# Destination of the elementwise products in the expert dot-product stage, in a fused window-attention and product-key expert kernel

A Trainium2 kernel in raw Bass, reviewed for correctness before it was run.

## The reference

~~~python
import numpy as np
import jax
import jax.numpy as jnp
def _softmax(x, axis=-1):
    return jax.nn.softmax(x, axis=axis)
def _gelu(x):
    return jax.nn.gelu(x, approximate=True)
def _silu(x):
    return jax.nn.silu(x)
def _sigmoid(x):
    return jax.nn.sigmoid(x)
def _layernorm(x, axis=-1, eps=1e-05):
    m = jnp.mean(x, axis=axis, keepdims=True)
    v = jnp.var(x, axis=axis, keepdims=True)
    return (x - m) / jnp.sqrt(v + eps)
def _scatter_add(tgt, idx, src, axis=0):
    return tgt.at[idx].add(src)
def _segment_sum(src, seg, n):
    return jax.ops.segment_sum(src, seg, n)
kernel_name = 'mk_seq_preln_d1_jaxref_r4_1765f0'
def setup_inputs(seed: int=0):
    np.random.seed(seed)
    _w = jnp.asarray
    def _L0_attn_setup():
        import jax, jax.numpy as jnp
        import numpy as np
        H = 256
        W_CTX = 2
        def _local_attention(x, Wq, bq, Wk, bk, Wv, bv):
            B, S, Hd = x.shape
            Q = x @ Wq + bq
            K = x @ Wk + bk
            V = x @ Wv + bv
            w = W_CTX
            win = 2 * w + 1
            idx = jnp.arange(S)[:, None] + jnp.arange(-w, w + 1)[None, :]
            valid = (idx >= 0) & (idx < S)
            idx_c = jnp.clip(idx, 0, S - 1)
            Kw = K[:, idx_c]
            Vw = V[:, idx_c]
            scores = jnp.einsum('bsh,bswh->bsw', Q, Kw) / jnp.sqrt(jnp.float32(Hd))
            scores = jnp.where(valid[None], scores, -jnp.inf)
            probs = jax.nn.softmax(scores, axis=-1)
            return jnp.einsum('bsw,bswh->bsh', probs, Vw)
        key = jax.random.key(seed)
        ks = jax.random.split(key, 7)
        B, S = (4, 512)
        sd = 1.0 / np.sqrt(H)
        inp = {'sequence_output': jax.random.normal(ks[0], (B, S, H), dtype=jnp.float32), 'Wq': jax.random.uniform(ks[1], (H, H), jnp.float32, -sd, sd), 'bq': jax.random.uniform(ks[2], (H,), jnp.float32, -sd, sd), 'Wk': jax.random.uniform(ks[3], (H, H), jnp.float32, -sd, sd), 'bk': jax.random.uniform(ks[4], (H,), jnp.float32, -sd, sd), 'Wv': jax.random.uniform(ks[5], (H, H), jnp.float32, -sd, sd), 'bv': jax.random.uniform(ks[6], (H,), jnp.float32, -sd, sd)}
        return inp
    _L0_attn_in = _L0_attn_setup()
    def _L0_ffn_setup():
        import jax, jax.numpy as jnp
        import numpy as np
        B, S, H = (2, 256, 256)
        KD, NH, K = (128, 8, 8)
        NE = 16384
        NK = 64
        EPS = 1e-05
        key = jax.random.key(seed)
        ks = jax.random.split(key, 5)
        inputs = jax.random.normal(ks[0], (B, S, H), jnp.float32)
        bn_gamma = jnp.ones((H,), jnp.float32)
        bn_beta = jnp.zeros((H,), jnp.float32)
        w_q = jax.random.normal(ks[1], (2 * NH * KD, H), jnp.float32) * (1.0 / np.sqrt(H))
        keys_p = jax.random.normal(ks[2], (NH, NK, 2, KD), jnp.float32) * 0.02
        lim = float(np.sqrt(6.0 / (NE + H)))
        down = jax.random.uniform(ks[3], (NE, H), jnp.float32, -lim, lim)
        up = jax.random.uniform(ks[4], (NE, H), jnp.float32, -lim, lim)
        return {'inputs': inputs, 'bn_gamma': bn_gamma, 'bn_beta': bn_beta, 'w_q': w_q, 'keys_p': keys_p, 'down': down, 'up': up}
    _L0_ffn_in = _L0_ffn_setup()
    _d = {'L0_attn_sequence_output': _L0_attn_in['sequence_output'], 'L0_attn_Wq': _L0_attn_in['Wq'], 'L0_attn_bq': _L0_attn_in['bq'], 'L0_attn_Wk': _L0_attn_in['Wk'], 'L0_attn_bk': _L0_attn_in['bk'], 'L0_attn_Wv': _L0_attn_in['Wv'], 'L0_attn_bv': _L0_attn_in['bv'], 'L0_ffn_bn_gamma': _L0_ffn_in['bn_gamma'], 'L0_ffn_bn_beta': _L0_ffn_in['bn_beta'], 'L0_ffn_w_q': _L0_ffn_in['w_q'], 'L0_ffn_keys_p': _L0_ffn_in['keys_p'], 'L0_ffn_down': _L0_ffn_in['down'], 'L0_ffn_up': _L0_ffn_in['up']}
    _x0 = _d['L0_attn_sequence_output']
    _d['L0_attn_sequence_output'] = jax.random.normal(jax.random.fold_in(jax.random.key(seed), 1), (2, 4096, 256), dtype=_x0.dtype)
    del _x0
    return _d
def reference(L0_attn_sequence_output, L0_attn_Wq, L0_attn_bq, L0_attn_Wk, L0_attn_bk, L0_attn_Wv, L0_attn_bv, L0_ffn_bn_gamma, L0_ffn_bn_beta, L0_ffn_w_q, L0_ffn_keys_p, L0_ffn_down, L0_ffn_up):
    def _L0_attn_ref(sequence_output, Wq, bq, Wk, bk, Wv, bv):
        import jax, jax.numpy as jnp
        import numpy as np
        H = 256
        W_CTX = 2
        def _local_attention(x, Wq, bq, Wk, bk, Wv, bv):
            B, S, Hd = x.shape
            Q = x @ Wq + bq
            K = x @ Wk + bk
            V = x @ Wv + bv
            w = W_CTX
            win = 2 * w + 1
            idx = jnp.arange(S)[:, None] + jnp.arange(-w, w + 1)[None, :]
            valid = (idx >= 0) & (idx < S)
            idx_c = jnp.clip(idx, 0, S - 1)
            Kw = K[:, idx_c]
            Vw = V[:, idx_c]
            scores = jnp.einsum('bsh,bswh->bsw', Q, Kw) / jnp.sqrt(jnp.float32(Hd))
            scores = jnp.where(valid[None], scores, -jnp.inf)
            probs = jax.nn.softmax(scores, axis=-1)
            return jnp.einsum('bsw,bswh->bsh', probs, Vw)
        return _local_attention(sequence_output, Wq, bq, Wk, bk, Wv, bv)
    def _L0_ffn_ref(inputs, bn_gamma, bn_beta, w_q, keys_p, down, up):
        import jax, jax.numpy as jnp
        import numpy as np
        B, S, H = (2, 256, 256)
        KD, NH, K = (128, 8, 8)
        NE = 16384
        NK = 64
        EPS = 1e-05
        b, s, d = inputs.shape
        x = inputs.reshape(b * s, d)
        mean = x.mean(axis=0)
        var = x.var(axis=0)
        xn = (x - mean) * jax.lax.rsqrt(var + EPS) * bn_gamma + bn_beta
        xn = xn.reshape(b, s, d)
        q = (xn @ w_q.T).reshape(b, s, 2, NH, KD).transpose(2, 0, 1, 3, 4)
        sim = jnp.einsum('pbnhd,hkpd->pbnhk', q, keys_p)
        scores, idx = jax.lax.top_k(sim, K)
        all_scores = (scores[0][..., :, None] + scores[1][..., None, :]).reshape(b, s, NH, K * K)
        all_idx = (idx[0][..., :, None] * NK + idx[1][..., None, :]).reshape(b, s, NH, K * K)
        sc, pk = jax.lax.top_k(all_scores, K)
        indices = jnp.take_along_axis(all_idx, pk, axis=-1)
        wd = down[indices]
        hmid = jnp.einsum('bnd,bnhkd->bnhk', inputs, wd)
        hmid = jax.nn.sigmoid(sc) * jax.nn.gelu(hmid, approximate=False)
        wu = up[indices]
        return jnp.einsum('bnhk,bnhkd->bnd', hmid, wu)
    x = L0_attn_sequence_output
    x = x + _L0_attn_ref(_layernorm(x, axis=-1), L0_attn_Wq, L0_attn_bq, L0_attn_Wk, L0_attn_bk, L0_attn_Wv, L0_attn_bv)
    x = x + _L0_ffn_ref(_layernorm(x, axis=-1), L0_ffn_bn_gamma, L0_ffn_bn_beta, L0_ffn_w_q, L0_ffn_keys_p, L0_ffn_down, L0_ffn_up)
    return x
_drawn_inputs = setup_inputs
def setup_inputs(seed=0):
    import zlib
    import numpy as np
    out = dict(_drawn_inputs(seed))
    spreads = {'L0_ffn_bn_gamma': (1.0, 0.6), 'L0_ffn_bn_beta': (0.0, 0.8)}
    factors = {'L0_attn_bq': 8.0,
     'L0_attn_bk': 8.0,
     'L0_ffn_w_q': 8.0,
     'L0_ffn_keys_p': 8.0,
     'L0_ffn_down': 8.0,
     'L0_ffn_up': 8.0}
    for name, (base, spread) in spreads.items():
        noise = np.random.default_rng([zlib.crc32(name.encode()), seed]).standard_normal(out[name].shape)
        drawn = base * np.exp(spread * noise) if base else spread * noise
        out[name] = jnp.asarray(drawn.astype(out[name].dtype))
    for name, factor in factors.items():
        out[name] = (out[name] * factor).astype(out[name].dtype)
    return out
~~~

## The kernel before

This version failed with a data race:

~~~text
RaceCondition: Single-core race (core 0)
WRITE(prod) without proper synchronization with prior op WRITE(prod) which is DVE instruction #845, but this WRITE is only synchronized with DVE instructions through #844.
Prior Instruction I-4308 : DVE TENSOR_TENSOR_REDUCE wait:S[rows_in0]>=128 out=[dt.float32@prod_set:[[1024, 128], [1, 256]], dt.float32@hid0_set:[[64, 128], [1, 1]]] in=[dt.float32@rows_set:[[32768, 128], [1, 256]], dt.float32@bank3_set:[[512, 128], [1, 256]], 0, 1] isa_opcode=174 verify=True op_name=TENSOR_TENSOR_REDUCE rd1_en=True subdim=0 shape=CustomDveShape.TTSS imm2=0.0 row=1 perf_max=0 stateful=False 
Current Instruction I-4312 : DVE TENSOR_TENSOR_REDUCE out=[dt.float32@prod_set:[[1024, 128], [1, 256]], dt.float32@hid0_set+4:[[64, 128], [1, 1]]] in=[dt.float32@rows_set+2048:[[32768, 128], [1, 256]], dt.float32@bank3_set:[[512, 128], [1, 256]], 0, 1] isa_opcode=174 verify=True op_name=TENSOR_TENSOR_REDUCE rd1_en=True subdim=0 shape=CustomDveShape.TTSS imm2=0.0 row=1 perf_max=0 stateful=False 
~~~

~~~python
import concourse.bass as bass
from concourse import mybir
from contextlib import ExitStack
def window_attention_peer_kernel(
    nc: bass.Bass,
    x: bass.AP,
    wq: bass.AP,
    bq: bass.AP,
    wk: bass.AP,
    bk: bass.AP,
    wv: bass.AP,
    bv: bass.AP,
    gamma: bass.AP,
    beta: bass.AP,
    w_query: bass.AP,
    keys_t: bass.AP,
    table: bass.AP,
    out: bass.AP,
):
    f32 = mybir.dt.float32
    u32 = mybir.dt.uint32
    ALU = mybir.AluOpType
    ACT = mybir.ActivationFunctionType
    AX = mybir.AxisListType
    P = 128
    NB, S, H = x.shape
    HC = H // P
    W = 2
    QS = P - 2 * W
    STEPS = (S - P) // QS + 1
    assert (STEPS - 1) * QS + P == S
    SCALE = float(H) ** -0.5
    EPS = 1e-5
    FAR = -1.0e30
    NH = 8
    K = 8
    NK = keys_t.shape[2]
    UNITS = 2 * NH
    TOKENS = NB * S
    TILES = TOKENS // P
    ctx = ExitStack()
    with ctx:
        def sb(name, shape, dt=f32):
            return ctx.enter_context(nc.sbuf_tensor(name, shape, dt))
        def sem(name):
            return ctx.enter_context(nc.semaphore(name))
        x_s = x.rearrange("b s d -> s b d")
        x2_d = nc.dram_tensor("x2_scratch", (NB, S, H), f32, kind="Internal").ap()
        ln2_d = nc.dram_tensor("ln2_scratch", (NB, S, H), f32, kind="Internal").ap()
        x2_s = x2_d.rearrange("b s d -> s b d")
        ln2_s = ln2_d.rearrange("b s d -> s b d")
        x2_t = x2_d.rearrange("b s d -> (b s) d")
        ln2_t = ln2_d.rearrange("b s d -> (b s) d")
        out_t = out.rearrange("b s d -> (b s) d")
        ident = sb("ident", [P, P])
        band = sb("band", [P, P])
        valid = sb("valid", [P, 3])
        iota8 = sb("iota8", [P, K])
        ones_row = sb("ones_row", [1, P])
        wq_sb = sb("wq_sb", [P, HC, H])
        wk_sb = sb("wk_sb", [P, HC, H])
        wv_sb = sb("wv_sb", [P, HC, H])
        bq_sb = sb("bq_sb", [P, HC])
        bk_sb = sb("bk_sb", [P, HC])
        bv_sb = sb("bv_sb", [P, H])
        gamma_sb = sb("gamma_sb", [P, HC])
        beta_sb = sb("beta_sb", [P, HC])
        fold = sb("fold", [P, HC, UNITS * NK])
        fold_n = sb("fold_n", [P, HC, UNITS * NK])
        fold_b = sb("fold_b", [1, UNITS * NK])
        rows = sb("rows", [P, NH, K, 2 * H])
        flat = rows[:, :, :, :].rearrange("p a b c -> p (a b c)")
        spot = [0]
        def shared(*dims):
            n = 1
            for d in dims:
                n *= d
            v = flat[:, spot[0]:spot[0] + n]
            spot[0] += n
            assert spot[0] <= NH * K * 2 * H
            names = "abcd"[:len(dims)]
            if len(dims) == 1:
                return v
            return v.rearrange(f"p ({' '.join(names)}) -> p {' '.join(names)}",
                               **{c: d for c, d in zip(names, dims)})
        wquery_sb = shared(UNITS, H)
        keys_sb = shared(UNITS, NK)
        xa = [shared(NB, H) for _ in range(2)]
        xr = [shared(NB, H) for _ in range(2)]
        ln = shared(NB, H)
        lnT = shared(HC, NB, P)
        qT = shared(HC, NB * P)
        kT = shared(HC, NB * P)
        v_sb = [shared(NB, H) for _ in range(2)]
        sm = shared(NB, P)
        pr = shared(NB, P)
        prT = shared(NB, P)
        x2 = [shared(NB, H) for _ in range(2)]
        ln2 = [shared(NB, H) for _ in range(2)]
        sq = shared(NB, H)
        acc = shared(3, 2, NB * H)
        bst = sb("bst", [P, 4, 6])
        mv = sb("mv", [P, 4, 2])
        veps = sb("veps", [P, 4])
        lnv = sb("lnv", [P, 4])
        y0 = sb("y0", [P, 4])
        y2 = sb("y2", [P, 4])
        y3 = sb("y3", [P, 4])
        y4 = sb("y4", [P, 4])
        rstd = sb("rstd", [P, 4])
        nmax = sb("nmax", [P, NB])
        rsum = [sb(f"rsum{i}", [P, NB]) for i in range(2)]
        rcp = sb("rcp", [P, NB])
        bs = sb("bs", [P, 12, HC])
        lnb = [sb(f"lnb{i}", [P, H]) for i in range(2)]
        xres = [sb(f"xres{i}", [P, H]) for i in range(2)]
        lnbT = sb("lnbT", [P, HC, P])
        top = sb("top", [P, UNITS, K])
        topi = sb("topi", [P, UNITS, K], u32)
        pair = sb("pair", [P, NH, K * K])
        best = sb("best", [P, NH, K])
        besti = sb("besti", [P, NH * K], u32)
        pos = sb("pos", [P, 2, NH * K], u32)
        hot = sb("hot", [P, 2, NH * K, K])
        hotv = sb("hotv", [P, 2, NH * K, K])
        part = sb("part", [P, 2, NH * K])
        idx = [sb(f"idx{i}", [P, NH * K], u32) for i in range(2)]
        sig = [sb(f"sig{i}", [P, NH * K]) for i in range(2)]
        hid = [sb(f"hid{i}", [P, NH * K]) for i in range(2)]
        erf = [sb(f"erf{i}", [P, NH * K]) for i in range(2)]
        gel = [sb(f"gel{i}", [P, NH * K]) for i in range(2)]
        coef = [sb(f"coef{i}", [P, NH * K]) for i in range(2)]
        diag = [sb(f"diag{i}", [P, K, P]) for i in range(2)]
        prod = sb("prod", [P, 4, H])
        outb = [sb(f"outb{i}", [P, H]) for i in range(2)]
        bank = [ctx.enter_context(nc.psum_tensor(f"bank{i}", [P, 512], f32)) for i in range(8)]
        ps_t = bank[0][:, :].rearrange("p (c b t) -> p c b t", c=HC, b=NB)
        ps_q = bank[1][:, :].rearrange("p (m t) -> p m t", m=HC)
        ps_k = bank[2][:, :].rearrange("p (m t) -> p m t", m=HC)
        ps_v = bank[3][:, :].rearrange("p (b d) -> p b d", b=NB)
        ps_s = bank[4][:, 0:NB * P].rearrange("p (b t) -> p b t", b=NB)
        ps_pt = bank[5][:, 0:NB * P].rearrange("p (b t) -> p b t", b=NB)
        ps_o = bank[6][:, :].rearrange("p (b d) -> p b d", b=NB)
        ps_f = bank[7]
        ps_st = bank[7][:, 0:4].rearrange("p (s c) -> p s c", s=2)
        ps_bt = bank[0][:, 0:HC * P].rearrange("p (c t) -> p c t", c=HC)
        ps_sim = [bank[1], bank[2]]
        ps_ln = [bank[3][:, 0:H], bank[6][:, 0:H]]
        ps_y = [bank[4][:, 0:H], bank[5][:, 0:H]]
        weights_in = sem("weights_in")
        fold_in = sem("fold_in")
        xa_in = [sem(f"xa_in{i}") for i in range(2)]
        xr_in = [sem(f"xr_in{i}") for i in range(2)]
        x2_out = [sem(f"x2_out{i}") for i in range(2)]
        ln2_out = [sem(f"ln2_out{i}") for i in range(2)]
        lnb_in = [sem(f"lnb_in{i}") for i in range(2)]
        xres_in = [sem(f"xres_in{i}") for i in range(2)]
        rows_in = [sem(f"rows_in{h}") for h in range(NH)]
        out_done = [sem(f"out_done{i}") for i in range(2)]
        const_step = sem("const_step")
        const_ready = sem("const_ready")
        mv_set = sem("mv_set")
        bn_seen = sem("bn_seen")
        mv_ready = sem("mv_ready")
        veps_ready = sem("veps_ready")
        lnv_ready = sem("lnv_ready")
        seed_ready = sem("seed_ready")
        newton = sem("newton")
        rcp_ready = sem("rcp_ready")
        x2_ready = sem("x2_ready")
        ln_ready = sem("ln_ready")
        ln2_ready = sem("ln2_ready")
        v_ready = sem("v_ready")
        masked = sem("masked")
        nmax_ready = sem("nmax_ready")
        q_ready = sem("q_ready")
        k_ready = sem("k_ready")
        prT_ready = sem("prT_ready")
        lnT_ready = sem("lnT_ready")
        p_ready = sem("p_ready")
        t_done = sem("t_done")
        q_done = sem("q_done")
        k_done = sem("k_done")
        v_done = sem("v_done")
        pt_done = sem("pt_done")
        s_done = sem("s_done")
        o_done = sem("o_done")
        sq_ready = sem("sq_ready")
        stats_added = sem("stats_added")
        fold_done = sem("fold_done")
        fold_copied = sem("fold_copied")
        stat_done = sem("stat_done")
        bs_step = sem("bs_step")
        bs_veps = sem("bs_veps")
        bs_lnv = sem("bs_lnv")
        bs_seed = sem("bs_seed")
        shift_ready = sem("shift_ready")
        fold_n_ready = sem("fold_n_ready")
        shift_done = sem("shift_done")
        fold_b_ready = sem("fold_b_ready")
        bt_done = sem("bt_done")
        lnbT_ready = sem("lnbT_ready")
        psln_ready = sem("psln_ready")
        sim_done = sem("sim_done")
        top_ready = sem("top_ready")
        topi_ready = sem("topi_ready")
        pair_ready = sem("pair_ready")
        best_ready = sem("best_ready")
        besti_ready = sem("besti_ready")
        pos_ready = sem("pos_ready")
        hot_ready = sem("hot_ready")
        hotv_ready = sem("hotv_ready")
        part_ready = sem("part_ready")
        idx_ready = sem("idx_ready")
        sig_ready = sem("sig_ready")
        hid_ready = sem("hid_ready")
        erf_ready = sem("erf_ready")
        gel_ready = sem("gel_ready")
        coef_ready = sem("coef_ready")
        diag_ready = sem("diag_ready")
        rows_used = sem("rows_used")
        outb_ready = sem("outb_ready")
        block = ctx.enter_context(nc.Block())
        def known(i):
            return isinstance(i, int)
        def is_step(i):
            return not known(i) or 0 <= i < STEPS
        def is_tile(t):
            return not known(t) or 0 <= t < TILES
        def wait(eng, s, value):
            if not known(value) or value > 0:
                eng.wait_ge(s, value)
        def wait_apart(eng, s, value):
            if not known(value) or value > 0:
                eng.wait_ge(s, value)
                eng.nop(nofuse=True)
        def rounds(eng, first, last, body, regular_from, regular_to):
            for i in range(first, regular_from):
                body(i // 2, i % 2)
            with eng.Fori(regular_from // 2, (regular_to + 1) // 2) as half:
                body(half, 0)
                body(half, 1)
            for i in range(regular_to + 1, last + 1):
                body(i // 2, i % 2)
        A_FROM, A_TO = 4, 29
        B_FROM, B_TO = 4, 61
        @block.sync
        def _(sp):
            for dst, src in ((wq_sb, wq), (wk_sb, wk), (wv_sb, wv)):
                sp.dma_start(dst[:, :, :], src.rearrange("(c p) n -> p c n", p=P)).then_inc(weights_in, 16)
            sp.dma_start(bv_sb[:, :], bv.rearrange("(a n) -> a n", a=1).broadcast_to([P, H])).then_inc(weights_in, 16)
            for dst, src in ((bq_sb, bq), (bk_sb, bk), (gamma_sb, gamma), (beta_sb, beta)):
                sp.dma_start(dst[:, :], src.rearrange("(c p) -> p c", p=P),
                             allow_slow_non_contiguous=True).then_inc(weights_in, 16)
            def attention(half, par):
                i = 2 * half + par
                if is_step(i + 2):
                    wait(sp, ln_ready, i + 1)
                    sp.dma_start(xa[par], x_s[bass.ds(QS * (i + 2), P), :, :]).then_inc(xa_in[par], 16)
                if is_step(i - 1):
                    wait(sp, x2_ready, i - 2)
                    sp.dma_start(xr[1 - par], x_s[bass.ds(QS * (i - 1), P), :, :]).then_inc(xr_in[1 - par], 16)
                if is_step(i - 2):
                    n = i - 2
                    lo = 0 if known(n) and n == 0 else W
                    hi = P if known(n) and n == STEPS - 1 else P - W
                    wait(sp, x2_ready, n + 1)
                    sp.dma_start(x2_s[bass.ds(QS * n + lo, hi - lo), :, :], x2[par][lo:hi]).then_inc(x2_out[par], 16)
                    wait(sp, ln2_ready, n + 1)
                    sp.dma_start(ln2_s[bass.ds(QS * n + lo, hi - lo), :, :], ln2[par][lo:hi]).then_inc(ln2_out[par], 16)
            for i in (-2, -1):
                attention(i // 2, i % 2)
                if i == -2:
                    sp.dma_start(wquery_sb, w_query.rearrange("(u p) n -> p u n", p=P)).then_inc(fold_in, 16)
                    sp.dma_start(keys_sb, keys_t).then_inc(fold_in, 16)
            rounds(sp, 0, STEPS + 1, attention, A_FROM, A_TO)
            for par in range(2):
                n = (STEPS + 1 - par) // 2
                sp.wait_ge(x2_out[par], 16 * n)
                sp.wait_ge(ln2_out[par], 16 * n)
            def experts(half, par):
                t = 2 * half + par
                if is_tile(t + 1):
                    wait(sp, bt_done, t)
                    wait(sp, psln_ready, t)
                    sp.dma_start(lnb[1 - par][:, :], ln2_t[bass.ds(P * (t + 1), P), :]).then_inc(lnb_in[1 - par], 16)
                if is_tile(t):
                    wait(sp, outb_ready, t - 1)
                    sp.dma_start(xres[par][:, :], x2_t[bass.ds(P * t, P), :]).then_inc(xres_in[par], 16)
                if is_tile(t - 1):
                    wait(sp, outb_ready, t)
                    sp.dma_start(out_t[bass.ds(P * (t - 1), P), :], outb[1 - par][:, :]).then_inc(out_done[1 - par], 16)
            rounds(sp, -1, TILES, experts, B_FROM, B_TO)
            for par in range(2):
                sp.wait_ge(out_done[par], 16 * TILES // 2)
        @block.gpsimd
        def _(pool):
            g = nc.gpsimd
            g.memset(ident[:, :], 0.0).then_inc(const_step, 1)
            g.memset(band[:, :], 0.0).then_inc(const_step, 1)
            g.memset(valid[:, :], 1.0).then_inc(const_step, 1)
            g.memset(ones_row[:, :], 1.0).then_inc(const_step, 1)
            g.iota(iota8[:, :], [[1, K]], base=0, channel_multiplier=0,
                   allow_small_or_imprecise_dtypes=True).then_inc(const_step, 1)
            pool.wait_ge(const_step, 5)
            g.affine_select(out=ident[:, :], in_=ident[:, :], compare_op=ALU.not_equal, fill=1.0,
                            base=0, pattern=[[-1, P]], channel_multiplier=1).then_inc(const_step, 1)
            g.affine_select(out=band[:, :], in_=band[:, :], compare_op=ALU.is_ge, fill=FAR,
                            base=W, pattern=[[-1, P]], channel_multiplier=1).then_inc(const_step, 1)
            g.affine_select(out=valid[:, 0:2], in_=valid[:, 0:2], compare_op=ALU.is_ge, fill=0.0,
                            base=P - W - 1, pattern=[[0, 2]], channel_multiplier=-1).then_inc(const_step, 1)
            pool.wait_ge(const_step, 8)
            g.affine_select(out=band[:, :], in_=band[:, :], compare_op=ALU.is_ge, fill=FAR,
                            base=W, pattern=[[1, P]], channel_multiplier=-1).then_inc(const_step, 1)
            g.affine_select(out=valid[:, 1:3], in_=valid[:, 1:3], compare_op=ALU.is_ge, fill=0.0,
                            base=-W, pattern=[[0, 2]], channel_multiplier=1).then_inc(const_step, 1)
            pool.wait_ge(const_step, 10)
            g.memset(rcp[:, :], 1.0).then_inc(const_ready, 1)
            def batch_sums(half, par):
                n = 2 * half + par
                kind = 0 if known(n) and n == 0 else 2 if known(n) and n == STEPS - 1 else 1
                first = kind != 1 or (known(n) and n == 1)
                l2 = ln2[par].rearrange("p b d -> p (b d)")
                wait(pool, ln2_ready, n + 1)
                if first:
                    g.tensor_copy(acc[:, kind, 0, :], l2).then_inc(stats_added, 1)
                    g.tensor_tensor(acc[:, kind, 1, :], l2, l2, ALU.mult).then_inc(stats_added, 1)
                else:
                    wait(pool, stats_added, 2 * n)
                    g.tensor_tensor(sq.rearrange("p b d -> p (b d)"), l2, l2, ALU.mult).then_inc(sq_ready, 1)
                    g.tensor_tensor(acc[:, kind, 0, :], acc[:, kind, 0, :], l2, ALU.add).then_inc(stats_added, 1)
                    wait(pool, sq_ready, n - 1)
                    g.tensor_tensor(acc[:, kind, 1, :], acc[:, kind, 1, :],
                                    sq.rearrange("p b d -> p (b d)"), ALU.add).then_inc(stats_added, 1)
            rounds(pool, 0, STEPS - 1, batch_sums, 4, 31)
            def gather(half, par):
                t = 2 * half + par
                wait_apart(pool, idx_ready, t + 1)
                for h in range(NH):
                    wait_apart(pool, rows_used, NH * (t - 1) + h + 1)
                    for k in range(K):
                        g.indirect_dma_start(
                            out=rows[:, h, k, :], out_offset=None, in_=table,
                            in_offset=bass.IndirectOffsetOnAxis(ap=idx[par][:, K * h + k:K * h + k + 1], axis=0),
                        ).then_inc(rows_in[h], 16)
            rounds(pool, 0, TILES - 1, gather, 4, 63)
        @block.tensor
        def _(pe):
            mm = nc.tensor.matmul
            pe.wait_ge(const_ready, 1)
            pe.wait_ge(fold_in, 32)
            for n in range(4):
                c, u0 = n // 2, NH * (n % 2)
                pe.wait_ge(fold_copied, n) if n else None
                for u in range(u0, u0 + NH):
                    last = mm(ps_f[:, (u - u0) * NK:(u - u0 + 1) * NK], wquery_sb[:, u, c * P:(c + 1) * P],
                              keys_sb[:, u, :], start=True, stop=True)
                last.then_inc(fold_done, 1)
            pe.wait_ge(weights_in, 16 * 8)
            def transposes(n):
                wait(pe, ln_ready, n + 1)
                for c in range(HC):
                    for b in range(NB):
                        last = nc.tensor.transpose(ps_t[:, c, b, :], ln[:, b, c * P:(c + 1) * P], ident[:, :])
                last.then_inc(t_done, 1)
            def attention(half, par):
                i = 2 * half + par
                if is_step(i):
                    wait(pe, lnT_ready, i + 1)
                    for ps, w, freed, done in ((ps_q, wq_sb, q_ready, q_done), (ps_k, wk_sb, k_ready, k_done)):
                        wait(pe, freed, i)
                        for m in range(HC):
                            for c in range(HC):
                                last = mm(ps[:, m, :], w[:, c, m * P:(m + 1) * P],
                                          lnT[:, c, :, :].rearrange("p b t -> p (b t)"),
                                          start=(c == 0), stop=(c == HC - 1))
                        last.then_inc(done, 1)
                    wait(pe, v_ready, i)
                    for b in range(NB):
                        for c in range(HC):
                            last = mm(ps_v[:, b, :], lnT[:, c, b, :], wv_sb[:, c, :], start=(c == 0), stop=(c == HC - 1))
                    last.then_inc(v_done, 1)
                if is_step(i - 1):
                    wait(pe, prT_ready, i - 1)
                    wait(pe, p_ready, i)
                    for b in range(NB):
                        last = nc.tensor.transpose(ps_pt[:, b, :], pr[:, b, :], ident[:, :])
                    last.then_inc(pt_done, 1)
                if is_step(i + 1):
                    transposes(i + 1)
                if is_step(i):
                    wait(pe, q_ready, i + 1)
                    wait(pe, k_ready, i + 1)
                    for b in range(NB):
                        for c in range(HC):
                            last = mm(ps_s[:, b, :], qT[:, c, b * P:(b + 1) * P], kT[:, c, b * P:(b + 1) * P],
                                      start=(c == 0), stop=(c == HC - 1))
                    last.then_inc(s_done, 1)
                if is_step(i - 1):
                    wait(pe, prT_ready, i)
                    wait(pe, v_ready, i)
                    wait(pe, x2_ready, i - 1)
                    for b in range(NB):
                        last = mm(ps_o[:, b, :], prT[:, b, :], v_sb[1 - par][:, b, :], start=True, stop=True)
                    last.then_inc(o_done, 1)
            rounds(pe, -1, STEPS, attention, 4, 31)
            pe.wait_ge(stats_added, 2 * STEPS)
            pe.wait_ge(fold_copied, 4)
            for s in range(2):
                for c in range(HC):
                    parts = [(kind, b) for kind in range(3) for b in range(NB)]
                    for n, (kind, b) in enumerate(parts):
                        lo = b * H + c * P
                        last = mm(ps_st[:, s, c:c + 1], acc[:, kind, s, lo:lo + P], valid[:, kind:kind + 1],
                                  start=(n == 0), stop=(n == len(parts) - 1))
            last.then_inc(stat_done, 1)
            pe.wait_ge(shift_ready, 1)
            for n in range(2):
                for c in range(HC):
                    last = mm(ps_sim[n][0:1, :], bs[:, 10, c:c + 1], fold[:, c, n * 512:(n + 1) * 512],
                              start=(c == 0), stop=(c == HC - 1))
            last.then_inc(shift_done, 1)
            pe.wait_ge(fold_b_ready, 1)
            pe.wait_ge(fold_n_ready, 1)
            def add_experts(t, par, h):
                wait(pe, diag_ready, NH * t + h + 1)
                for k in range(K):
                    last = mm(ps_y[par], diag[h % 2][:, k, :], rows[:, h, k, H:2 * H],
                              start=(h == 0 and k == 0), stop=(h == NH - 1 and k == K - 1))
                last.then_inc(rows_used, 1)
            def experts(half, par):
                t = 2 * half + par
                if is_tile(t + 1):
                    wait(pe, lnbT_ready, t + 1)
                    wait(pe, lnb_in[1 - par], 16 * (half + 1 + par))
                    for c in range(HC):
                        last = nc.tensor.transpose(ps_bt[:, c, :], lnb[1 - par][:, c * P:(c + 1) * P], ident[:, :])
                    last.then_inc(bt_done, 1)
                if is_tile(t - 1):
                    add_experts(t - 1, 1 - par, NH - 1)
                if is_tile(t + 1):
                    wait(pe, lnbT_ready, t + 2)
                    wait(pe, topi_ready, UNITS * (t + 1))
                    for n in range(2):
                        cols = slice(n * 512, (n + 1) * 512)
                        for c in range(HC):
                            mm(ps_sim[n][:, :], lnbT[:, c, :], fold_n[:, c, cols], start=(c == 0), stop=False)
                        last = mm(ps_sim[n][:, :], ones_row[:, :], fold_b[:, cols], start=False, stop=True)
                    last.then_inc(sim_done, 1)
                if is_tile(t):
                    wait(pe, outb_ready, t - 1)
                    for h in range(NH - 1):
                        add_experts(t, par, h)
            rounds(pe, -1, TILES, experts, B_FROM, B_TO)
        @block.scalar
        def _(act):
            a = nc.scalar.activation
            act.wait_ge(weights_in, 16 * 8)
            for n in range(4):
                c, u0 = n // 2, NH * (n % 2)
                act.wait_ge(fold_done, n + 1)
                a(fold[:, c, u0 * NK:(u0 + NH) * NK], ps_f[:, :], ACT.Copy).then_inc(fold_copied, 1)
            def attention(half, par):
                i = 2 * half + par
                if is_step(i):
                    wait(act, q_done, i + 1)
                    for m in range(HC):
                        last = a(qT[:, m, :], ps_q[:, m, :], ACT.Identity, bias=bq_sb[:, m:m + 1])
                    last.then_inc(q_ready, 1)
                wait(act, veps_ready, i + 2)
                a(lnv[:, :], veps[:, :], ACT.Ln).then_inc(lnv_ready, 1)
                wait(act, lnv_ready, i + 2)
                a(y0[:, :], lnv[:, :], ACT.Exp, scale=-0.5).then_inc(seed_ready, 1)
                if is_step(i):
                    wait(act, k_done, i + 1)
                    for m in range(HC):
                        last = a(kT[:, m, :], ps_k[:, m, :], ACT.Identity, bias=bk_sb[:, m:m + 1])
                    last.then_inc(k_ready, 1)
                if is_step(i - 1):
                    wait(act, pt_done, i)
                    a(prT, ps_pt, ACT.Copy).then_inc(prT_ready, 1)
                if is_step(i + 1):
                    wait(act, t_done, i + 2)
                    a(lnT, ps_t, ACT.Copy).then_inc(lnT_ready, 1)
                if is_step(i):
                    wait(act, nmax_ready, i + 1)
                    for b in range(NB):
                        last = a(pr[:, b, :], sm[:, b, :], ACT.Exp, bias=nmax[:, b:b + 1],
                                 accum_out=rsum[par][:, b:b + 1])
                    last.then_inc(p_ready, 1)
            rounds(act, -1, STEPS + 1, attention, 4, 31)
            act.wait_ge(bs_veps, 1)
            a(bs[:, 4, :], bs[:, 3, :], ACT.Ln).then_inc(bs_lnv, 1)
            act.wait_ge(bs_lnv, 1)
            a(bs[:, 5, :], bs[:, 4, :], ACT.Exp, scale=-0.5).then_inc(bs_seed, 1)
            act.wait_ge(shift_done, 1)
            for n in range(2):
                last = a(fold_b[:, n * 512:(n + 1) * 512], ps_sim[n][0:1, :], ACT.Copy)
            last.then_inc(fold_b_ready, 1)
            def spread(t, par, h):
                wait(act, rows_used, NH * t + h - 1)
                wait(act, coef_ready, NH * t + h + 1)
                for k in range(K):
                    last = a(diag[h % 2][:, k, :], ident[:, :], ACT.Copy, scale=coef[par][:, K * h + k:K * h + k + 1])
                last.then_inc(diag_ready, 1)
            def experts(half, par):
                t = 2 * half + par
                if is_tile(t + 1):
                    wait(act, bt_done, t + 2)
                    a(lnbT[:, :, :], ps_bt, ACT.Copy).then_inc(lnbT_ready, 1)
                    wait(act, hid_ready, NH * t)
                    wait(act, lnb_in[1 - par], 16 * (half + 1 + par))
                    a(ps_ln[1 - par], lnb[1 - par][:, :], ACT.Copy).then_inc(psln_ready, 1)
                if is_tile(t - 1):
                    spread(t - 1, 1 - par, NH - 1)
                if is_tile(t):
                    for h in range(NH):
                        wait(act, hid_ready, NH * t + h + 1)
                        cols = slice(K * h, K * (h + 1))
                        a(erf[par][:, cols], hid[par][:, cols], ACT.Erf, scale=0.5 ** 0.5).then_inc(erf_ready, 1)
                        if h:
                            spread(t, par, h - 1)
                        if h == 4 and is_tile(t + 1):
                            wait(act, best_ready, NH * (t + 2))
                            a(sig[1 - par][:, :], best[:, :, :].rearrange("p h k -> p (h k)"),
                              ACT.Sigmoid).then_inc(sig_ready, 1)
                elif is_tile(t + 1):
                    wait(act, best_ready, NH * (t + 2))
                    a(sig[1 - par][:, :], best[:, :, :].rearrange("p h k -> p (h k)"),
                      ACT.Sigmoid).then_inc(sig_ready, 1)
            rounds(act, -1, TILES, experts, B_FROM, B_TO)
        @block.vector
        def _(dve):
            v = nc.vector
            v.memset(mv[:, :, :], 1.0).then_inc(mv_set, 1)
            dve.wait_ge(mv_set, 1)
            dve.wait_ge(const_ready, 1)
            dve.wait_ge(weights_in, 16 * 8)
            def refine(var, y, a1, a2, a3, res, count, base):
                v.tensor_tensor(a1, y, y, ALU.mult).then_inc(count, 1)
                wait(dve, count, base + 1)
                v.tensor_tensor(a2, a1, var, ALU.mult).then_inc(count, 1)
                wait(dve, count, base + 2)
                v.tensor_scalar(a3, a2, -0.5, 1.5, ALU.mult, ALU.add).then_inc(count, 1)
                wait(dve, count, base + 3)
                v.tensor_tensor(res, y, a3, ALU.mult).then_inc(count, 1)
                wait_apart(dve, count, base + 4)
            def attention(half, par):
                i = 2 * half + par
                ahead, behind = is_step(i + 1), is_step(i - 2)
                if behind:
                    n = i - 2
                    wait(dve, p_ready, n + 1)
                    v.reciprocal(rcp[:, :], rsum[par][:, :]).then_inc(rcp_ready, 1)
                if ahead:
                    wait(dve, xa_in[1 - par], 16 * (half + 1 + par))
                    for b in range(NB):
                        last = v.bn_stats(bst[:, b, :], xa[1 - par][:, b, :])
                if behind:
                    wait(dve, rcp_ready, n + 1)
                    wait(dve, o_done, n + 1)
                    wait(dve, xr_in[par], 16 * half)
                    wait(dve, x2_out[par], 16 * (half - 1))
                    for b in range(NB):
                        last = v.scalar_tensor_tensor(x2[par][:, b, :], ps_o[:, b, :], rcp[:, b:b + 1],
                                                      xr[par][:, b, :], ALU.mult, ALU.add)
                    last.then_inc(x2_ready, 1)
                    wait(dve, x2_ready, n + 1)
                    for b in range(NB):
                        last = v.bn_stats(bst[:, NB + b, :], x2[par][:, b, :])
                lo, hi = 0 if ahead else NB, 2 * NB if behind else NB
                if ahead or behind:
                    last.then_inc(bn_seen, 1)
                    wait_apart(dve, bn_seen, i + 2)
                    for b in range(lo, hi):
                        last = v.bn_aggr(mv[:, b, :], bst[:, b, :])
                    last.then_inc(mv_ready, 1)
                else:
                    v.memset(y2[:, :], 1.0).then_inc(bn_seen, 1)
                    v.memset(y3[:, :], 1.0).then_inc(mv_ready, 1)
                wait(dve, mv_ready, i + 2)
                v.tensor_scalar(veps[:, :], mv[:, :, 1], EPS, None, ALU.add).then_inc(veps_ready, 1)
                if is_step(i):
                    wait(dve, v_done, i + 1)
                    wait(dve, o_done, i - 1)
                    v.tensor_tensor(v_sb[par], ps_v, bv_sb[:, :].unsqueeze(1).broadcast_to([P, NB, H]),
                                    ALU.add).then_inc(v_ready, 1)
                wait(dve, seed_ready, i + 2)
                refine(veps[:, :], y0[:, :], y2[:, :], y3[:, :], y4[:, :], rstd[:, :], newton, 4 * (i + 1))
                if ahead:
                    wait(dve, t_done, i + 1)
                    for b in range(NB):
                        last = v.tensor_scalar(ln[:, b, :], xa[1 - par][:, b, :], mv[:, b, 0:1], rstd[:, b:b + 1],
                                               ALU.subtract, ALU.mult)
                    last.then_inc(ln_ready, 1)
                if behind:
                    wait(dve, ln2_out[par], 16 * (half - 1))
                    wait(dve, stats_added, 2 * (n - 1))
                    for b in range(NB):
                        last = v.tensor_scalar(ln2[par][:, b, :], x2[par][:, b, :], mv[:, NB + b, 0:1],
                                               rstd[:, NB + b:NB + b + 1], ALU.subtract, ALU.mult)
                    last.then_inc(ln2_ready, 1)
                if is_step(i):
                    wait(dve, s_done, i + 1)
                    v.scalar_tensor_tensor(sm, ps_s, SCALE, band[:, :].unsqueeze(1).broadcast_to([P, NB, P]),
                                           ALU.mult, ALU.add).then_inc(masked, 1)
                    wait(dve, masked, i + 1)
                    v.tensor_reduce(nmax[:, :], sm, AX.X, ALU.max, negate=True).then_inc(nmax_ready, 1)
            rounds(dve, -1, STEPS + 1, attention, 4, 31)
            count = [0]
            def then(ins):
                count[0] += 1
                ins.then_inc(bs_step, 1)
                dve.wait_ge(bs_step, count[0])
            dve.wait_ge(stat_done, 1)
            mean, ex2, msq, var_e, _, seed, a1, a2, a3, inv, shift, fac = (bs[:, n, :] for n in range(12))
            then(v.tensor_scalar(mean, ps_st[:, 0, :], 1.0 / TOKENS, None, ALU.mult))
            then(v.tensor_scalar(ex2, ps_st[:, 1, :], 1.0 / TOKENS, EPS, ALU.mult, ALU.add))
            then(v.tensor_tensor(msq, mean, mean, ALU.mult))
            v.tensor_tensor(var_e, ex2, msq, ALU.subtract).then_inc(bs_veps, 1)
            dve.wait_ge(bs_seed, 1)
            then(v.tensor_tensor(a1, seed, seed, ALU.mult))
            then(v.tensor_tensor(a2, a1, var_e, ALU.mult))
            then(v.tensor_scalar(a3, a2, -0.5, 1.5, ALU.mult, ALU.add))
            then(v.tensor_tensor(inv, seed, a3, ALU.mult))
            then(v.tensor_tensor(fac, inv, gamma_sb[:, :], ALU.mult))
            then(v.tensor_tensor(a1, mean, fac, ALU.mult))
            v.tensor_tensor(shift, beta_sb[:, :], a1, ALU.subtract).then_inc(shift_ready, 1)
            for c in range(HC):
                last = v.tensor_scalar(fold_n[:, c, :], fold[:, c, :], fac[:, c:c + 1], None, ALU.mult)
            last.then_inc(fold_n_ready, 1)
            def dots(t, half, par, h):
                if h == 0:
                    wait(dve, psln_ready, t + 1)
                wait(dve, rows_in[h], 16 * K * (t + 1))
                for k in range(K):
                    last = v.tensor_tensor_reduce(
                        out=prod[:, k % 4, :], in0=rows[:, h, k, 0:H], in1=ps_ln[par], scale=1.0, scalar=0.0,
                        op0=ALU.mult, op1=ALU.add, accum_out=hid[par][:, K * h + k:K * h + k + 1])
                last.then_inc(hid_ready, 1)
            def gate(t, par, h):
                cols = slice(K * h, K * (h + 1))
                n = NH * t + h + 1
                wait(dve, erf_ready, n)
                if h == 0:
                    wait(dve, sig_ready, t + 1)
                v.scalar_tensor_tensor(gel[par][:, cols], erf[par][:, cols], 1.0, hid[par][:, cols],
                                       ALU.add, ALU.mult).then_inc(gel_ready, 1)
                wait(dve, gel_ready, n)
                v.scalar_tensor_tensor(coef[par][:, cols], gel[par][:, cols], 0.5, sig[par][:, cols],
                                       ALU.mult, ALU.mult).then_inc(coef_ready, 1)
            def best_keys(n, p):
                if p == 0:
                    wait_apart(dve, sim_done, n + 1)
                for u in range(p * NH, (p + 1) * NH):
                    v.max(top[:, u, :], ps_sim[p][:, (u - p * NH) * NK:(u - p * NH + 1) * NK]).then_inc(top_ready, 1)
                wait_apart(dve, top_ready, UNITS * n + (p + 1) * NH)
                for u in range(p * NH, (p + 1) * NH):
                    v.max_index(topi[:, u, :], top[:, u, :],
                                ps_sim[p][:, (u - p * NH) * NK:(u - p * NH + 1) * NK]).then_inc(topi_ready, 1)
                if p == 1:
                    first = top[:, 0:NH, :].unsqueeze(3).broadcast_to([P, NH, K, K])
                    second = top[:, NH:UNITS, :].unsqueeze(2).broadcast_to([P, NH, K, K])
                    v.tensor_tensor(pair[:, :, :].rearrange("p h (i j) -> p h i j", i=K), first, second,
                                    ALU.add).then_inc(pair_ready, 1)
            def best_pairs(n):
                wait(dve, sig_ready, n)
                wait_apart(dve, pair_ready, n + 1)
                for h in range(NH):
                    v.max(best[:, h, :], pair[:, h, :]).then_inc(best_ready, 1)
                wait_apart(dve, best_ready, NH * (n + 1))
                for h in range(NH):
                    last = v.max_index(besti[:, K * h:K * (h + 1)], best[:, h, :], pair[:, h, :])
                last.then_inc(besti_ready, 1)
            def name_rows(n, par):
                wait(dve, besti_ready, n + 1)
                v.tensor_scalar(pos[:, 0, :], besti[:, :], 3, None, ALU.logical_shift_right).then_inc(pos_ready, 1)
                v.tensor_scalar(pos[:, 1, :], besti[:, :], K - 1, None, ALU.bitwise_and).then_inc(pos_ready, 1)
                wait(dve, pos_ready, 2 * (n + 1))
                v.tensor_tensor(hot[:, :, :, :].rearrange("p s n k -> p (s n) k"),
                                pos[:, :, :].rearrange("p s n -> p (s n)").unsqueeze(2).broadcast_to([P, 2 * NH * K, K]),
                                iota8[:, :].unsqueeze(1).broadcast_to([P, 2 * NH * K, K]),
                                ALU.is_equal).then_inc(hot_ready, 1)
                wait(dve, hot_ready, n + 1)
                wait(dve, topi_ready, UNITS * (n + 1))
                for s in range(2):
                    v.tensor_tensor(hotv[:, s, :, :].rearrange("p (h k) m -> p h k m", h=NH),
                                    hot[:, s, :, :].rearrange("p (h k) m -> p h k m", h=NH),
                                    topi[:, s * NH:(s + 1) * NH, :].unsqueeze(2).broadcast_to([P, NH, K, K]),
                                    ALU.mult).then_inc(hotv_ready, 1)
                wait(dve, hotv_ready, 2 * (n + 1))
                v.tensor_reduce(part[:, :, :], hotv[:, :, :, :], AX.X, ALU.add).then_inc(part_ready, 1)
                wait(dve, part_ready, n + 1)
                v.scalar_tensor_tensor(idx[par][:, :], part[:, 0, :], float(NK), part[:, 1, :],
                                       ALU.mult, ALU.add).then_inc(idx_ready, 1)
            def finish(t, half, par):
                wait(dve, rows_used, NH * (t + 1))
                wait(dve, xres_in[par], 16 * (half + 1))
                wait(dve, out_done[par], 16 * half)
                v.tensor_tensor(outb[par][:, :], ps_y[par], xres[par][:, :], ALU.add).then_inc(outb_ready, 1)
            def experts(half, par):
                t = 2 * half + par
                for h in range(NH):
                    if is_tile(t):
                        dots(t, half, par, h)
                    if h == 0 and is_tile(t - 1):
                        gate(t - 1, 1 - par, NH - 1)
                    if h > 0 and is_tile(t):
                        gate(t, par, h - 1)
                    if is_tile(t + 1):
                        if h in (0, 1):
                            best_keys(t + 1, h)
                        if h == 2:
                            best_pairs(t + 1)
                        if h == 3:
                            name_rows(t + 1, 1 - par)
                    if h == 4 and is_tile(t - 1):
                        finish(t - 1, half if par else half - 1, 1 - par)
            rounds(dve, -1, TILES, experts, B_FROM, B_TO)
def kernel(L0_attn_sequence_output, L0_attn_Wq, L0_attn_bq, L0_attn_Wk, L0_attn_bk, L0_attn_Wv, L0_attn_bv,
           L0_ffn_bn_gamma, L0_ffn_bn_beta, L0_ffn_w_q, L0_ffn_keys_p, L0_ffn_down, L0_ffn_up):
    import numpy as np
    import concourse.bacc as bacc
    from concourse.bass_utils import run_bass_kernel_spmd
    keys = np.asarray(L0_ffn_keys_p)
    nh, nk, halves, kd = keys.shape
    arrays = {
        "x": L0_attn_sequence_output, "wq": L0_attn_Wq, "bq": L0_attn_bq, "wk": L0_attn_Wk, "bk": L0_attn_bk,
        "wv": L0_attn_Wv, "bv": L0_attn_bv, "gamma": L0_ffn_bn_gamma, "beta": L0_ffn_bn_beta,
        "w_query": L0_ffn_w_q,
        "keys_t": keys.transpose(3, 2, 0, 1).reshape(kd, halves * nh, nk),
        "table": np.concatenate([np.asarray(L0_ffn_down), np.asarray(L0_ffn_up)], axis=1),
    }
    arrays = {n: np.ascontiguousarray(a) for n, a in arrays.items()}
    nc = bacc.Bacc("TRN2", target_bir_lowering=False, num_devices=1)
    args = [nc.dram_tensor(n, a.shape, mybir.dt.from_np(a.dtype), kind="ExternalInput").ap()
            for n, a in arrays.items()]
    shape = arrays["x"].shape
    out = nc.dram_tensor("out", shape, mybir.dt.float32, kind="ExternalOutput").ap()
    window_attention_peer_kernel(nc, *args, out)
    r = run_bass_kernel_spmd(nc, [arrays], core_ids=[0])
    return r.results[0]["out"]
~~~

## The change

The expert stage computes each selected expert's hidden value as a dot product between a gathered `down` row and the normalised token, using `tensor_tensor_reduce` with `accum_out`. Only the accumulated sum is wanted; the elementwise products are a by-product. The change removes the four-slot `prod` scratch and lets each instruction write its products over the `down` half of the row it has just read. Every one of the 64 instructions of a tile then has its own destination, and no later instruction reads that half before the next gather replaces it.

~~~diff
--- before.py
+++ after.py
@@ -130,9 +130,8 @@
         erf = [sb(f"erf{i}", [P, NH * K]) for i in range(2)]
         gel = [sb(f"gel{i}", [P, NH * K]) for i in range(2)]
         coef = [sb(f"coef{i}", [P, NH * K]) for i in range(2)]
         diag = [sb(f"diag{i}", [P, K, P]) for i in range(2)]
-        prod = sb("prod", [P, 4, H])
         outb = [sb(f"outb{i}", [P, H]) for i in range(2)]
         bank = [ctx.enter_context(nc.psum_tensor(f"bank{i}", [P, 512], f32)) for i in range(8)]
         ps_t = bank[0][:, :].rearrange("p (c b t) -> p c b t", c=HC, b=NB)
         ps_q = bank[1][:, :].rearrange("p (m t) -> p m t", m=HC)
@@ -634,9 +633,9 @@
                     wait(dve, psln_ready, t + 1)
                 wait(dve, rows_in[h], 16 * K * (t + 1))
                 for k in range(K):
                     last = v.tensor_tensor_reduce(
-                        out=prod[:, k % 4, :], in0=rows[:, h, k, 0:H], in1=ps_ln[par], scale=1.0, scalar=0.0,
+                        out=rows[:, h, k, 0:H], in0=rows[:, h, k, 0:H], in1=ps_ln[par], scale=1.0, scalar=0.0,
                         op0=ALU.mult, op1=ALU.add, accum_out=hid[par][:, K * h + k:K * h + k + 1])
                 last.then_inc(hid_ready, 1)
             def gate(t, par, h):
                 cols = slice(K * h, K * (h + 1))
~~~

## The check

The check is the build for the chip, then a run in the instruction-level simulator with its race detector on. The run must end, and the outputs must be finite and agree with the reference within bounds. The ways it can end:

A. it passes
B. a data race: two accesses to the same memory (SBUF, PSUM or DRAM) that nothing orders, a PSUM bank conflict among them
C. a semaphore race: a wait that different increments can meet, or an increment or clear that is not ordered with a wait and can change what the wait sees
D. deadlock or hang: instructions wait on each other for ever, whether the build finds the cycle, the simulator stops, or the run times out
E. NaN or inf turns up in an output or on the way
F. wrong values: finite, but they differ from the reference by more than the check allows
G. a read of memory that was never written or still holds another tile's data, or an access out of bounds
H. the build refuses the kernel: no space, an operand or instruction that the hardware rules do not allow, or a check of the builder such as low-precision accumulation
I. the chip stops the program with an error

## The review, before the run

The earlier race was a DVE write against a DVE write. With `prod[:, k % 4, :]`, k=4 rewrote the slot of k=0 and nothing waited in between. The detector does not take program order on DVE as ordering, so every DVE reuse after the change needs a semaphore path or an explicit drain.

**rows, the changed buffer (highest risk).**
- Within a tile, `rows[:, h, k, 0:H]` is a separate 256-float range for each (h, k). Input and output are the same access pattern inside one elementwise instruction.
- The gather's write comes before the DVE read and write through `wait(dve, rows_in[h], 16 * K * (t + 1))`. Eight DMAs of 16 give 128 per tile, which matches.
- PE reads only `H:2 * H`, so it never sees the products.
- The next gather waits for `rows_used` at `NH * (t - 1) + h + 1`. That increment follows `diag_ready`, then `coef_ready`, `gel_ready`, `erf_ready` and `hid_ready`. `hid_ready` sits on the last of the eight reductions, so the new DVE writes are ordered before the DMA overwrites them. The same chain orders the DVE write of tile t before that of tile t+1.
- The attention buffers aliased in `flat` are retired before `idx_ready` lets the first gather run.

**hid, erf, gel, coef, sig.**
- `accum_out` columns are distinct.
- The rewrite two tiles later follows the `erf_ready` wait (ACT reader) and the `gel_ready` wait (DVE reader).
- `coef` is rewritten after `erf_ready` of the tile between, which ACT issues after the old `spread`.
- `sig[1 - par]` is written at h==4, after `hid_ready` reaches NH·t+5. The last `gate` of tile t-1 lies before that point on DVE.

**Selection buffers on DVE.**
- `top` is rewritten after the `pair_ready` wait, and `pair` after `besti_ready`.
- `best` is rewritten after `sig_ready` and `besti_ready`.
- `pos`, `hot` and `hotv` each have a self-wait.
- `part` has no direct wait after the `idx` instruction, but `dots` of that tile waits for gathers that depend on `idx_ready`.
- `idx[par]` is rewritten after all `rows_in` of its older tile.

**PSUM.**
- `ps_ln` alternates banks 3 and 6. ACT refills after `hid_ready` NH·t, when tile t-1 is finished.
- `ps_y` alternates banks 4 and 5, guarded by `outb_ready` t-1.
- `ps_sim` waits for `topi_ready` UNITS·(t+1), and `ps_bt` for `lnbT_ready`.
- Only one accumulation group is open per bank, so no `first_mm` clears another group's bits.

**diag.** Global head g = NH·t+h waits for `rows_used` of g-1, which means head g-2 is done with that slot.

**Deadlock.**
- In trip t, DVE runs `dots(t,0)` and `gate(t-1,7)` before `best_keys(t+1,0)`.
- That gate releases ACT's `spread(t-1,7)`, then PE's last head, then `sim(t+1)`, so no cycle forms.
- Pool needs `rows_used` NH·t only for h=7, and PE supplies it at that same point.
- `finish(t-1)` at h==4 needs only work already issued. SP's `lnb` load for t+1 comes before its wait on `outb_ready` t.

**Loop counts.**
- TILES is 64. DVE runs -1..3, then `Fori` 2..30 for t=4..61, then 62..64.
- Each `out_done` reaches 512, equal to the final wait.
- `lnb_in` thresholds 16·(half+1+par) match both parities.
- No DMA is issued on a semaphore whose previous wait is still open.

**Build.** Removing `prod` only frees SBUF, and no reference to it is left. Shapes and dtype are unchanged; the operand form differs only in the output address.

**Numerics.** The exact GELU is `(erf + 1) * hid * 0.5`, times the sigmoid. The dot product uses the layer-normed token, as the reference does. Folding the queries into the keys changes rounding, so a few near-tied top-k choices among 65,536 may swap. Each swap moves one expert of 64 for one token.

The least trusted place is this top-k sensitivity, together with the expert stages after the first dot product, which the earlier run never reached. The in-place write itself closes cleanly.

Chances: A 84%, B 5%, C 1%, D 2%, E 1%, F 4%, G 1%, H 1%, I 1%.

Forecast: A.

## The result

The version passed the check.

## Why

**The earlier failure.** Both instructions in the message write `prod` at offset 0. The first carries `wait:S[rows_in0]>=128`, which is 16·8·(0+1), so it is tile 0, head 0. The second has `rows_set+2048` and `hid0_set+4`. In elements, 2048 is 4·512, so it is k=4. The slot `k % 4` had come round to 0, and the second instruction prints no wait. The detector had DVE complete only "through #844", while the first write was #845. Program order on DVE therefore did not count as an order.

**Inside one head.** The output is now `rows[:, h, k, 0:H]`. Each (h, k) has its own 256 floats at a stride of 512, so the 64 reductions of a tile write 64 disjoint ranges. No write meets another, and none needs a semaphore between them. The `accum_out` columns `K * h + k` were already distinct.

**Input and output in one place.** `in0` and `out` are the same access pattern, each product replaces the element it came from, and the sum goes to `hid`. The build, the detector and the value check all accepted this. A second read of the `down` half would find products, but the code has none. In the expert stage PE reads only `rows[:, h, k, H:2 * H]` of that buffer. Writing the products to that half instead would have destroyed the `up` rows (not run).

**Gather before reduction.** `wait(dve, rows_in[h], 16 * K * (t + 1))` asks for 128 per tile. Pool issues eight DMAs of 16 on `rows_in[h]` per tile, so the wait is met only when all eight have finished.

**Reduction before the next gather.** This order matters more now, because `rows` has gained a writer.
- The last reduction increments `hid_ready`.
- ACT's Erf waits for `hid_ready` at `NH * t + h + 1`.
- `gate` waits for `erf_ready`, then `gel_ready`, and raises `coef_ready`.
- `spread` waits for `coef_ready` and raises `diag_ready`.
- `add_experts` waits for `diag_ready`, and its last matmul raises `rows_used`.
- Pool's gather for tile t waits with `wait_apart(pool, rows_used, NH * (t - 1) + h + 1)`, which is that same head of the tile before.

`rows_used` was needed for PE's reads of the `up` half; through this chain it also covers DVE's writes to the `down` half. A wait one count lower would let the gather overwrite a head whose `up` rows PE may still be reading (not run).

**Attention buffers in the same bytes.** `flat` overlays them on `rows`. SP waits for the last `x2_out` and `ln2_out` before it loads any `lnb`, PE waits for `stats_added` before it reads `acc`, and the first gather waits for `idx_ready`, which follows both. The earlier run had already got as far as the first dot products without a race report.

**Later expert stages.** The earlier run stopped at k=4 of the first head, so it says nothing about `gate`, `spread`, `add_experts` or `finish`. Only this pass covers them, and the wait counts agree with it.

**What is not settled.** The pass does not show how many near-tied top-k choices differ from the reference, only that the outputs stay within bounds. It also does not show whether eight `prod` slots would have sufficed.

## On a chip

No run on a chip is shown. The Trainium skill's "VectorE: DVE Perf Modes" reports wrong results for partly overlapping operands of single-source copies that use both ports; the reduction here has two tensor inputs and an exact overlap, and the old instruction printed `perf_max=0`, but this in-place form on silicon is not shown. Near-tied top-k choices could also fall differently there if Ln, Exp or matmul rounding differs from the simulator's.

## The review in hindsight

The forecast was right. The deciding step was to read from the earlier message that DVE order alone does not count, and then to test the new destination in both directions. Within a tile the 64 ranges are disjoint. Across tiles the next DMA into the same bytes waits for `rows_used`, which the review traced back through `diag_ready`, `coef_ready`, `gel_ready` and `erf_ready` to `hid_ready` on the last reduction.

It also noted that the stages after the first dot product had never been reached, and walked through their waits instead of leaning on the earlier run. That was the right place for the remaining doubt.

One point rested on less. That this reduction may write over its own input was justified only by the two patterns being equal and the operation elementwise; the earlier kernel had in-place Pool instructions, but no printed line showed that the builder and the detector accept the form for `tensor_tensor_reduce`. The pass supplied that.

## What to carry to other kernels

When a throwaway output needs a home, count the instructions between two uses of the same slot and find the semaphore wait between them; in the run above, a later DVE write was not ordered after an earlier one by program order. Writing the throwaway output over an input that has no later reader can give each instruction its own destination, if the inputs are disjoint, but it adds a writer to that buffer. Follow the existing release semaphore back and check that it also covers the new write, that no later instruction on any engine reads the overwritten part before it is refilled, and that the output does not partly overlap the input.
